# A change to a kernel

A Trainium2 kernel in raw Bass. Each change is traced through the code before it is run; then its result is given, and at the end why.

## The inputs

From the reference program:

~~~python
kernel_name = 'mk_gnn_preln_d4_gnn_r32_743ca8'
~~~

The reference program's inputs, by name, type and shape:

~~~text
x: float32 [625, 512]
src: int32 [20000]
dst: int32 [20000]
edge_type_10: int32 [20000]
edge_weight: float32 [20000]
node_vec1: float32 [625, 1]
L0_gnn_W1: float32 [512, 512]
L0_gnn_b1: float32 [512]
L0_gnn_W2: float32 [512, 512]
L0_gnn_b2: float32 [512]
L1_gnn_W1: float32 [512, 64]
L1_gnn_b1: float32 [64]
L1_gnn_W2: float32 [64, 512]
L1_gnn_b2: float32 [512]
L2_gnn_f_w1: float32 [64, 16]
L2_gnn_f_b1: float32 [16]
L2_gnn_f_w2: float32 [16, 16]
L2_gnn_f_b2: float32 [16]
L2_gnn_s1_w: float32 [4, 16, 512]
L2_gnn_s1_b: float32 [4, 512]
L2_gnn_b1_w: float32 [4, 16, 512]
L2_gnn_b1_b: float32 [4, 512]
L2_gnn_wq: float32 [4, 512, 512]
L2_gnn_bq: float32 [4, 512]
L2_gnn_wk: float32 [4, 512, 512]
L2_gnn_bk: float32 [4, 512]
L2_gnn_wv: float32 [4, 512, 512]
L2_gnn_bv: float32 [4, 512]
L2_gnn_wo: float32 [4, 512, 512]
L2_gnn_bo: float32 [4, 512]
L2_gnn_s2_w: float32 [4, 16, 512]
L2_gnn_s2_b: float32 [4, 512]
L2_gnn_b2_w: float32 [4, 16, 512]
L2_gnn_b2_b: float32 [4, 512]
L2_gnn_m_w1: float32 [4, 512, 512]
L2_gnn_m_b1: float32 [4, 512]
L2_gnn_m_w2: float32 [4, 512, 512]
L2_gnn_m_b2: float32 [4, 512]
L3_gnn_Wq: float32 [2, 512, 512]
L3_gnn_bq: float32 [2, 512]
L3_gnn_Wk: float32 [2, 512, 512]
L3_gnn_bk: float32 [2, 512]
L3_gnn_Wv: float32 [2, 512, 512]
L3_gnn_bv: float32 [2, 512]
L3_gnn_Ws: float32 [2, 512, 512]
L3_gnn_bs: float32 [2, 512]
L3_gnn_W1: float32 [512, 1024]
L3_gnn_b1: float32 [1024]
L3_gnn_W2: float32 [1024, 512]
L3_gnn_b2: float32 [512]
L3_gnn_ln_g: float32 [512]
L3_gnn_ln_b: float32 [512]
~~~

## The kernel

This version passes the check below. Parts that the changes do not touch are left out, as marked.

~~~python
from contextlib import ExitStack
import concourse.bass as bass
import numpy as np
from concourse import mybir
FP32, F32R = mybir.dt.float32, mybir.dt.float32r
BF16, FP16, I32, I16 = mybir.dt.bfloat16, mybir.dt.float16, mybir.dt.int32, mybir.dt.int16
ALU = mybir.AluOpType
ACT = mybir.ActivationFunctionType
N, D, E = 625, 512, 20000
TILES, R = 5, 125
C = D // 128
H2 = 314
# ... lines 13 to 24 left out
ET = E // R
CHUNKS = 5
CT = ET // CHUNKS
PACK = float(1 << 12)
# ... lines 29 to 37 left out
        self.before = list(counts)
# ... lines 39 to 103 left out
lo:t3_1 lo:t3_2 lo:t3_4 lo:t3_3 lo:pv2 lo:pv3 res:o0 st:o0 scl:n2_0 shift:n2_0 res:o1 st:o1 scl:n2_1 res:o2
st:o2 lo:a2_0 shift:n2_1 res:o3 scl:n2_2 shift:n2_2 st:o3 lo:a2_1 scl:n2_3 shift:n2_3 lo:a2_2 res:o4 st:o4
scl:n2_4 shift:n2_4 lo:a2_3 lo:a2_4 lo:f1 lo:f0 lo:f2 lo:f3 res:p0 st:p0 res:p1 st:p1 scl:n1_0 res:p2
shift:n1_0 st:p2 res:p3 lo:a1_0 scl:n1_1 shift:n1_1 st:p3 res:p4 scl:n1_2 shift:n1_2 lo:a1_1 vb:v0 st:p4
# ... lines 108 to 119 left out
spo0 scale:s0_0 ws2 scale:s0_1 spo1 scale:s0_2 spo2 scale:s0_3 scale:s0_4 row1:0 scale:s1_0 row1:1 scale:s1_1
row1:2 row1:3 scale:s1_2 scale:s1_3 row1:4 scale:s1_4 scale:s2_0 scale:s2_1 scale:s2_2 scale:s2_3 spp0
scale:s2_4 spf0 spp1 scale:s3_0 scale:s3_1 scale:s3_2 scale:s3_3 scale:s3_4 spo3 rstd:n2_0 spf1 spp2 rstd:n2_1
rstd:n2_2 spf2 spf3 rstd:n2_3 spp3 row2:0 rstd:n2_4 spv0 row2:1 row2:2 spv1 ws3 spv2 row2:3 rstd:n1_0
rstd:n1_1 spq0 spv3 row2:4 rstd:n1_2 spq1 spq2 rstd:n1_3 rstd:n1_4 spk0 spk1 spq3 spk2 spk3
# ... lines 125 to 157 left out
spw0 spw1 scale:s0_0 scale:s0_1 spw2 scale:s0_2 spw3 scale:s0_3 scale:s0_4 scale:s1_0 scale:s1_1 scale:s1_2
scale:s1_3 scale:s1_4 scale:s2_0 scale:s2_1 scale:s2_2 scale:s2_3 scale:s2_4 scale:s3_0 scale:s3_1 scale:s3_2
scale:s3_3 scale:s3_4 scale:s4_0 scale:s4_1 scale:s4_2 scale:s4_3 scale:s4_4 spq0 spq1 scale:s5_0 scale:s5_1
scale:s5_2 scale:s5_3 spk0 spk1 scale:s5_4 scale:s6_0 spv0 spv1 scale:s6_1 scale:s6_2 scale:s6_3 scale:s6_4
scale:s7_0 scale:s7_1 scale:s7_2 scale:s7_3 scale:s7_4 spv2 spv3 spq2 spq3 spk2 spk3
# ... lines 163 to 169 left out
def build(nc, a, out):
    sizes = dict(res=10240, mask=12576, w0=16384, w1=16384, w2=16384, yt=20480, qk=20096, v=20480,
# ... lines 172 to 193 left out
    res = sb("res", "res", [R, TILES, D])
# ... lines 195 to 203 left out
    rstd = small("rstd", [R, TILES])
    nmr = small("nmr", [R, TILES])
# ... lines 206 to 277 left out
    def split_weights(pool, steps, slot, split_sem, pieces=range(C), cols=D):
        for kk in pieces:
# ... lines 280 to 283 left out
            pool.tensor_tensor(w[slot][1][:, kk, 0:cols], w_raw[slot][:, kk, 0:cols],
                               w[slot][0][:, kk, 0:cols].bitcast(FP32), ALU.subtract).then_inc(split_sem, 1)
    def dve_stats(dve, steps, t, source, stats_done):
        steps.done(dve.bn_stats(stats[:, t, :], source))
        steps.wait(dve)
        own(dve)
        dve.bn_aggr(mv[:, t, :], stats[:, t, :]).then_inc(stats_done, 1)
    def pool_rstd(pool, steps, t, rstd_done):
        own(pool)
        steps.done(pool.tensor_scalar(rstd[:, t:t + 1], mv[:, t, 1:2], EPS, 1.0, ALU.add, ALU.mult))
        steps.wait(pool)
        steps.done(pool.tensor_tensor(rstd[:, t:t + 1], rstd[:, t:t + 1], neg_half[:, :], ALU.pow))
        steps.wait(pool)
        own(pool)
        pool.tensor_scalar(nmr[:, t:t + 1], mv[:, t, 0:1], rstd[:, t:t + 1], -1.0, ALU.mult,
                           ALU.mult).then_inc(rstd_done, 1)
    def act_hi(act, jobs, name, it, out_ap, in_ap, hi_done, bias=0.0):
        jobs.wait_filled(act, name, it)
        act.activation(out_ap, in_ap, ACT.Identity, bias=bias).then_inc(hi_done, 1)
# ... lines 303 to 316 left out
    def dve_scores(dve, jobs, u, it, scale):
# ... lines 318 to 321 left out
        dve.tensor_tensor_reduce(out=halves(prob[:, u % RING_P, :]), in0=wide(s, 0, R),
                                 in1=halves(mask[:, u % TILES, :]), scale=-scale, scalar=1e20, op0=ALU.add,
                                 op1=ALU.min, accum_out=low[:, o:o + 1]).then_inc(jobs.drained[s], 1)
    def act_exp(act, jobs, u, it, exp_done):
        jobs.wait_drained(act, f"s{u // TILES}_{u % TILES}", it)
        o = u % SMALL_RING
        act.activation(prob[:, u % RING_P, :], prob[:, u % RING_P, :], ACT.Exp, bias=low[:, o:o + 1], scale=-1.0,
# ... lines 329 to 347 left out
                           ALU.mult).then_inc(scaled, 1)
    def pt_view(part, t):
        return pt[part][:, :, t_slice(t)]
    cnt = sb("cnt", "p", [R, TILES, W])
    cnt_i = cnt[:].bitcast(I32)
    ids = [sb(n, "rows", [R, ET], I32, skip) for n, skip in (("dst_i", 0), ("src_i", 640))]
    dstf = sb("dstf", "rows", [R, ET], FP32, 1280)
    srcf = sb("srcf", "rows", [R, ET], FP32, 1920)
    srcm = sb("srcm", "rows", [R, ET], FP32, 2560)
    srcv = sb("srcv", "rows", [R, ET], FP32, 3200)
    upper = sb("upper", "rows", [R, ET], FP32, 3840)
    node = sb("node", "qk", [R, W], FP16)
    OH = 8
    oh_d = sb("oh_d", "qk", [R, OH, W], BF16, 1280)
    oh_s = sb("oh_s", "qk", [R, OH, H2], BF16, 1280 + OH * W * 2)
    OHA = (1, 3, 5, 7)
    nsrcm = sb("nsrcm", "rows", [R, ET], FP32, 4480)
    nsrcv = sb("nsrcv", "rows", [R, ET], FP32, 5120)
    away = sb("away", "qk", [R, len(OHA), H2], BF16, 1280 + OH * W * 2 + OH * H2 * 2)
    offset = sb("offset", "pt", [R, 1])
    above = sb("above", "ot", [R, TILES, H2], I16)
    below = sb("below", "ot", [R, TILES, H2], I16, 3200)
    sums = sb("sums", "ot", [R, TILES, W], I16, 6400)
    diagonal_ones = sb("diagonal_ones", "ot", [R, R], I16, 12800)
    above_last = sb("above_last", "ot", [R, TILES, H2], I32, 13056)
    h_pair = pair("h", "yt", [R, TILES, D])
    bi = pair("bi", "pt", [R, TILES, W])
    b2row = sb("b2row", "cond", [R, D])
    w_l1 = [t[:].rearrange("p c n -> p (c n)") for t in (w_raw[2], w[2][0], w[2][1])]
    one_row = sb("one_row", "v", [1, D], FP32, TILES * D * 4 + 3 * W * 4)
    CONST = TILES * D * 4 + 3 * W * 4 + D * 4
    f_w1 = sb("f_w1", "v", [64, COND], FP32, CONST)
    f_w2 = sb("f_w2", "v", [COND + 1, 128], FP32, CONST + 64)
    f_b1 = sb("f_b1", "v", [COND, 1], FP32, CONST + 576)
    freq = sb("freq", "v", [64, 1], FP32, CONST + 592)
    quarter = sb("quarter", "v", [64, 1], FP32, CONST + 608)
    shift = sb("shift", "v", [64, 1], FP32, CONST + 624)
    noise = sb("noise", "res", [64, W])
    angle = sb("angle", "res", [64, W])
    phase = sb("phase", "res", [64, W], FP32, W * 4)
    turns = sb("turns", "res", [64, W], I32, 2 * W * 4)
    emb = sb("emb", "res", [64, W], FP32, 2 * W * 4)
    pre = sb("pre", "res", [COND, W])
    sig = sb("sig", "res", [COND, W], FP32, W * 4)
    act1 = sb("act1", "res", [32, W], FP32, 3 * W * 4)
    def bank(n, cols=H2):
        return ps[n // 2][0:R, 512 * (n % 2):512 * (n % 2) + cols]
    s_ids, s_x0, s_node, s_idf = sem("ids_loaded"), sem("x_loaded"), sem("node_made"), sem("ids_ready")
    s_wl = [sem(f"w{n}_loaded") for n in range(3)]
    s_small = sem("columns_loaded")
    s_oh, s_oha, s_away, s_ohu = sem("onehots_ready"), sem("onehots_of_act_ready"), sem("distances"), sem("onehots_used")
    s_cf = sem("counts_filled")
    s_last, s_fa, s_fd = sem("last_counts_added"), sem("counts_above_as_floats"), sem("counts_below_ready")
    s_above, s_below = sem("counts_above"), sem("counts_below")
    s_added, s_ident = sem("counts_added"), sem("identity_made")
    s_st0, s_rs0, s_hn0, s_hh, s_hl = sem("a_stats"), sem("a_rstd"), sem("a_norm"), sem("a_hhi"), sem("a_hlo")
    s_k, s_fw, s_row1, s_wl1 = sem("constants_and_pads"), sem("c_weights_ready"), sem("b2row_loaded"), sem("l1_w_loaded")
    s_noise, s_wszero, s_wsz = sem("c_noise_loaded"), sem("ws_zeroed"), sem("ws_constant_rows")
# ... lines 406 to 411 stand in the diff
        sp.dma_start(x[:], a["x"].rearrange("(t p) f -> p t f", p=R)).then_inc(s_x0, 16)
        sp.wait_ge(s_x0, 16)
        for n, name in enumerate(("L0_gnn_W1", "L0_gnn_W2")):
            sp.dma_start(w_raw[n][:], a[name].rearrange("(c p) n -> p c n", p=128)).then_inc(s_wl[n], 16)
        with nc.allow_non_contiguous_dma("bias columns"):
            for dst, name, pat in ((b0c, "L0_gnn_b1", 1), (bq2, "L2_gnn_bq", 2), (bk2, "L2_gnn_bk", 2),
                                   (bm2, "L2_gnn_m_b1", 2), (bq3, "L3_gnn_bq", 2), (bk3, "L3_gnn_bk", 2),
                                   (bs3, "L3_gnn_bs", 2), (b1c3, "L3_gnn_b1", 1)):
                src = a[name] if pat == 1 else a[name].rearrange("b n -> (b n)")
                sp.dma_start(dst[:], src.rearrange("(c p) -> p c", p=128)).then_inc(s_small, 16)
            sp.dma_start(b1c[:], a["L1_gnn_b1"].rearrange("(n a) -> n a", a=1)).then_inc(s_small, 16)
            sp.dma_start(f_b1[:], a["L2_gnn_f_b1"].rearrange("(n a) -> n a", a=1)).then_inc(s_fw, 16)
        sp.dma_start(b2row[:], row(a["L0_gnn_b2"])).then_inc(s_row1, 16)
        sp.dma_start(f_w1[:], a["L2_gnn_f_w1"]).then_inc(s_fw, 16)
        sp.dma_start(w_l1[0][:, 0:4 * HID].rearrange("p (c n) -> p c n", c=C),
                     a["L1_gnn_W1"].rearrange("(c p) n -> p c n", p=128)).then_inc(s_wl1, 16)
        sp.dma_start(w_l1[0][0:HID, 4 * HID:4 * HID + D], a["L1_gnn_W2"]).then_inc(s_wl1, 16)
        sp.dma_start(w_l1[0][HID:HID + 1, 4 * HID:4 * HID + D],
                     a["L1_gnn_b2"].rearrange("(a n) -> a n", a=1)).then_inc(s_wl1, 16)
        sp.wait_ge(s_k, 2)
        for quad in range(4):
            cols = slice(32 * quad, 32 * quad + COND)
            sp.dma_start(f_w2[0:COND, cols], a["L2_gnn_f_w2"]).then_inc(s_fw, 16)
            sp.dma_start(f_w2[COND:COND + 1, cols], a["L2_gnn_f_b2"].rearrange("(a n) -> a n", a=1)).then_inc(s_fw, 16)
            sp.dma_start(f_w2[COND:COND + 1, 32 * quad + COND:32 * quad + COND + 2],
                         one_row[:, 0:2]).then_inc(s_fw, 16)
        sp.wait_ge(s_wszero, 1)
        for quad in range(4):
            sp.dma_start(ws_raw[32 * quad + COND + 1:32 * quad + COND + 2, 0, :], one_row[:]).then_inc(s_wsz, 16)
    def count_pool(pool):
        steps = Steps(s_pa)
        pool.iota(node[:], [[1, W]], base=0, channel_multiplier=0,
                  allow_small_or_imprecise_dtypes=True).then_inc(s_node, 1)
        steps.done(pool.memset(ident[:], 0.0))
        steps.wait(pool)
        steps.done(pool.affine_select(out=ident[:], in_=ident[:], compare_op=ALU.not_equal, fill=1.0, base=0,
                                      pattern=[[-1, 128]], channel_multiplier=1))
        steps.done(pool.memset(neg_half[:], -0.5))
        steps.done(pool.memset(offset[:], -0.49))
        steps.done(pool.memset(neg_one[:], -1.0))
        steps.done(pool.memset(one[:], 1.0))
# ... lines 453 to 461 stand in the diff
        for quad in range(2):
            part = slice(32 * quad, 32 * quad + 32)
            steps.done(pool.iota(freq[part, :], [[0, 1]], base=1, channel_multiplier=1,
                                 allow_small_or_imprecise_dtypes=True))
            steps.done(pool.memset(quarter[part, :], 0.25 * quad))
            steps.done(pool.memset(shift[part, :], float(np.pi / 2) * quad))
            steps.wait(pool)
        pool.tensor_scalar(freq[:], freq[:], float(np.float32(2 * np.pi / 16)), 1.0, ALU.mult,
                           ALU.mult).then_inc(s_k, 1)
# ... lines 471 to 480 stand in the diff
            pool.tensor_tensor(cnt_i[:, m, H2:W], cnt_i[:, m, H2:W], above_last[:, m, :], ALU.add).then_inc(s_last, 1)
        pool.wait_ge(s_hl, TILES)
        pool.memset(act1[:], 1.0).then_inc(s_k, 1)
        pool.memset(noise[:, N:W], 0.0).then_inc(s_k, 1)
    def count_dve(dve):
        steps = Steps(s_va)
        dve.wait_ge(s_ids, 32)
        dve.tensor_copy(dstf[:], ids[0][:]).then_inc(s_idf, 1)
        steps.done(dve.tensor_copy(srcf[:], ids[1][:]))
        steps.wait(dve)
        steps.done(dve.tensor_scalar(upper[:], srcf[:], float(H2), None, ALU.is_ge))
        steps.wait(dve)
        dve.tensor_scalar(srcv[:], upper[:], PACK - 1, 1.0, ALU.mult, ALU.add).then_inc(s_idf, 1)
        dve.scalar_tensor_tensor(out=srcm[:], in0=upper[:], scalar=-float(H2), in1=srcf[:], op0=ALU.mult,
                                 op1=ALU.add).then_inc(s_idf, 1)
        dve.wait_ge(s_idf, 3)
        dve.tensor_scalar(nsrcm[:], srcm[:], -1.0, None, ALU.mult).then_inc(s_idf, 1)
        dve.tensor_scalar(nsrcv[:], srcv[:], -1.0, None, ALU.mult).then_inc(s_idf, 1)
        dve.wait_ge(s_node, 1)
        def onehots(tile, o, first):
            if not first:
                dve.wait_ge(s_ohu, tile - OH + 1)
            dve.tensor_scalar(oh_d[:, o, :], node[:], dstf[:, bass.ds(tile, 1)], None,
                              ALU.is_equal).then_inc(s_oh, 1)
            if o not in OHA:
                dve.tensor_scalar(oh_s[:, o, :], node[:, 0:H2], srcm[:, bass.ds(tile, 1)],
                                  srcv[:, bass.ds(tile, 1)], ALU.is_equal, ALU.mult).then_inc(s_oh, 1)
        def unpack(c, m):
            n = c * TILES + m
            dve.wait_ge(s_above, n + 1)
            high, lower = (sums[:, m, H2:W], sums[:, m, 0:H2]) if c == 0 else (above[:, m, :], below[:, m, :])
            if c == CHUNKS - 1:
                high = above_last[:, m, :]
            dve.scalar_tensor_tensor(out=lower, in0=high, scalar=-PACK, in1=bank(n % 8), op0=ALU.mult,
                                     op1=ALU.add).then_inc(s_below, 1)
        def add(c):
            dve.wait_ge(s_below, (c + 1) * TILES)
            if c == 0:
                dve.wait_ge(s_ident, 1)
                steps.done(dve.tensor_copy(diagonal_ones[:], ident[0:R, 0:R]))
                steps.wait(dve)
                for m in range(TILES):
                    here = sums[:, m, t_slice(m)]
                    ins = dve.tensor_tensor(here, here, diagonal_ones[:], ALU.add)
            else:
                dve.wait_ge(s_added, c)
                steps.done(dve.tensor_tensor(sums[:, :, 0:H2], sums[:, :, 0:H2], below[:], ALU.add))
# ... lines 528 to 533 stand in the diff
                if c > 0 and o == TILES - 1:
                    for m in range(TILES):
# ... lines 536 to 554 stand in the diff
                unpack(CHUNKS - 1, m)
            if m > 0:
                dve.wait_ge(s_below, (CHUNKS - 1) * TILES + m)
                dve.tensor_tensor(cnt[:, m - 1, 0:H2], sums[:, m - 1, 0:H2], below[:, m - 1, :],
                                  ALU.add).then_inc(s_fd, 1)
    def count_act(act):
# ... lines 561 to 566 stand in the diff
                if c > 1:
                    act.wait_ge(s_added, c)
                high = above[:, m, :] if c else sums[:, m, H2:W]
                if c == CHUNKS - 1:
                    high = above_last[:, m, :]
                act.activation(high, bank(n % 8), ACT.Identity, bias=offset[:, 0:1],
                               scale=1 / PACK).then_inc(s_above, 1)
        def onehots(c, j, first=False, which=range(len(OHA))):
            for n in which:
                o = OHA[n]
                tile, nth = j * OH + (c * CT + o), j * len(OHA) + (c * (CT // OH) * len(OHA) + n)
                if not first:
                    act.wait_ge(s_oha, nth - len(OHA) + 1)
                act.activation(away[:, n, :], node[:, 0:H2], ACT.Abs,
                               bias=nsrcm[:, bass.ds(tile, 1)]).then_inc(s_away, 1)
                act.wait_ge(s_away, nth + 1)
                if not first:
                    act.wait_ge(s_ohu, tile - OH + 1)
                act.activation(oh_s[:, o, :], away[:, n, :], ACT.Relu, bias=srcv[:, bass.ds(tile, 1)],
                               scale=nsrcv[:, bass.ds(tile, 1)]).then_inc(s_oha, 1)
        for c in range(CHUNKS):
            onehots(c, 0, c == 0, range(2))
            if c > 0:
# ... lines 590 to 607 stand in the diff
            act.activation(cnt[:, m, H2:W], cnt_i[:, m, H2:W], ACT.Copy).then_inc(s_fa, 1)
    def count_pe(pe):
        before = [sum(1 if p in OHA else 2 for p in range(o + 1)) for o in range(OH)]
        by_act = [sum(p in OHA for p in range(o + 1)) for o in range(OH)]
        GROUPS = CT // OH
        def ready(c, j, o):
            pe.wait_ge(s_oh, j * before[-1] + (c * GROUPS * before[-1] + before[o]))
            if by_act[o]:
                pe.wait_ge(s_oha, j * by_act[-1] + (c * GROUPS * by_act[-1] + by_act[o]))
        def count(c, o, m, start=False, stop=False):
            return pe.matmul(bank((c * TILES + m) % 8), oh_d[:, o, t_slice(m)], oh_s[:, o, :], start=start, stop=stop)
        def edge_tile(c, j, o, stop=False):
            ready(c, j, o)
            for m in range(TILES):
                ins = count(c, o, m, stop=stop)
            ins.then_inc(s_ohu, 1)
        for c in range(CHUNKS):
            FREE = range(3) if c else range(TILES)
            for o in range(2):
                ready(c, 0, o)
                for m in FREE:
                    ins = count(c, o, m, start=o == 0)
            if c > 0:
                pe.wait_ge(s_below, (c + 1) * TILES - 8)
                for o in range(2):
                    for m in range(3, TILES):
                        ins = count(c, o, m, start=o == 0)
            ins.then_inc(s_ohu, 2)
            for o in range(2, OH):
                edge_tile(c, 0, o)
            with pe.Fori(1, GROUPS - 1) as j:
                for o in range(OH):
                    edge_tile(c, j, o)
            if c < CHUNKS - 1:
                for o in range(OH):
                    edge_tile(c, GROUPS - 1, o, o == OH - 1)
                pe.wait_ge(s_ohu, (c + 1) * CT)
                pe.sem_inc(s_cf, TILES)
            else:
                for m in range(TILES):
                    for o in range(OH):
                        if m == 0:
                            ready(c, GROUPS - 1, o)
                        ins = count(c, o, m, stop=o == OH - 1)
                    ins.then_inc(s_cf, 1)
    ai_hi = sb("ai_hi", "ot", [R, TILES, W], F32R)
    ai_lo = sb("ai_lo", "ot", [R, 3, W], F32R, TILES * W * 4)
    ai_lo2 = sb("ai_lo2", "v", [R, 2, W], F32R, TILES * D * 4)
    def ai(part, t):
        return ai_hi[:, t, :] if part == 0 else ai_lo[:, t, :] if t < 3 else ai_lo2[:, t - 3, :]
    agg = pair("agg", "qk", [128, C, W])
    ft = pair("ft", "yt", [128, C, W])
    scratch = [sb("scratch0", "v", [R, W], FP32, TILES * D * 4 + 2 * W * 4), sb("scratch1", "rows", [R, W])]
    ht1 = pair("ht1", "qk", [128, C, W])
    ONES = HID + 1
    EARLY, LATE = TILES - 1, N - 256
    r_t = sb("r_t", "pt", [HID, W], FP32, TILES * W * 4)
    r_nat = [sb(f"r_nat_{p}", "pt", [R, TILES, ONES], F32R, (TILES + 1 + n) * W * 4) for n, p in enumerate(("hi", "lo"))]
# ... lines 666 to 672 left out
    entry_names = [r_jobs.get(n, n) for n in begun([n for n in ENTRY_PE if n not in ("ga.1", "ga.2")])]
# ... lines 674 to 698 left out
    def split_ws(pool, steps):
# ... lines 700 to 702 left out
        steps.done(pool.tensor_tensor(ws[64:128], ws_raw[64:128], ws[64:128].bitcast(FP32), ALU.subtract))
# ... lines 704 to 707 left out
    def entry_sp(sp):
        load_ws(sp, 1, 0)
        sp.wait_ge(s_hl, TILES)
# ... lines 711 to 725 left out
    def entry_pool(pool, first):
        steps = Steps(s_p1)
        def split(part_in, high, lower, done):
# ... lines 729 to 731 left out
            pool.tensor_tensor(lower, part_in, high.bitcast(FP32), ALU.subtract).then_inc(done, 1)
        for op in ENTRY_POOL:
# ... lines 734 to 740 left out
            elif kind[:2] == "xb":
                if t == 0:
                    pool.wait_ge(s_row1, 16)
                    pool.wait_ge(s_hn0, TILES)
                pool.tensor_tensor(x[:, t, :], x[:, t, :], b2row[:], ALU.add).then_inc(s_xb1, 1)
            elif kind[:2] == "dg":
                entry.wait_drained(pool, f"b{t}")
                diagonal = mask[:, t, t_slice(t)]
                pool.tensor_tensor(diagonal, diagonal, ident[0:R, 0:R], ALU.subtract).then_inc(s_dg, 1)
# ... lines 750 to 768 left out
            elif kind == "rd":
                pool.wait_ge(s_st1, (TILES if name[0] == "p" else 0) + t + 1)
                pool_rstd(pool, steps, t, s_rs1)
            elif kind == "rd2":
                pool.wait_ge(s_sq, t + 1)
                own(pool)
                mean, variance = mv[:, t, 0:1], rstd[:, t:t + 1]
# ... lines 776 to 779 left out
                steps.done(pool.tensor_tensor(nmr[:, t:t + 1], mean, mean, ALU.mult))
                steps.wait(pool)
                steps.done(pool.tensor_tensor(variance, variance, nmr[:, t:t + 1], ALU.subtract))
# ... lines 783 to 788 left out
    def entry_act(act):
        steps = Steps(s_as)
        def hi(out_ap, in_ap):
            act.activation(out_ap, in_ap, ACT.Copy).then_inc(s_h1, 1)
        def five(ap, t):
            return ap[:, t, 0:N].rearrange("p (a b) -> p a b", a=TILES)
        for op in ENTRY_ACT:
# ... lines 796 to 800 left out
            elif kind == "mk":
                s = entry.at[name][0]
                act.wait_ge(s_l1, e_lo1.index(name) + 1)
                act.activation(five(mask, t), blocks(s, TILES, R), ACT.Copy).then_inc(entry.drained[s], 1)
# ... lines 805 to 810 left out
            elif kind == "pre":
                s = entry.wait_filled(act, "c1")
                act.activation(halves(pre[:]), wide(s, 0, COND), ACT.Identity,
                               bias=f_b1[:, 0:1]).then_inc(entry.drained[s], 1)
            elif kind == "exp":
                entry.wait_drained(act, "c1")
                act.activation(sig[:], pre[:], ACT.Exp, scale=-1.0).then_inc(s_cond, 1)
            elif kind[:2] == "mx":
# ... lines 819 to 822 left out
                steps.done(act.activation(logs, counts, ACT.Relu, bias=neg_one[:, 0:1]))
                steps.done(act.activation(counts, counts, ACT.Relu, bias=far[:, 0:1], scale=NOEDGE))
                steps.wait(act)
                act.activation(logs, logs, ACT.Ln, bias=one[:, 0:1]).then_inc(s_mx, 1)
            elif kind == "hi" and name[0] == "f":
# ... lines 828 to 830 left out
                steps.done(act.activation(wide(s), wide(s), ACT.Relu, bias=b0c[:, t:t + 1]))
                steps.wait(act)
                hi(halves(ft[0][:, t, :]), wide(s))
            elif kind == "hc":
                s = entry.wait_filled(act, "c2")
                act.wait_ge(s_xb1, TILES)
                act.activation(halves(cond[:]), wide(s), ACT.Copy).then_inc(s_cond, 1)
            elif kind == "nm":
                act.wait_ge(s_rs1, (TILES if name[0] == "p" else 0) + t + 1)
                sums = dict(accum_out=total[:, t:t + 1]) if name[0] == "p" else {}
                act.activation(res[:, t, :], x[:, t, :], ACT.Relu, bias=nmr[:, t:t + 1], scale=rstd[:, t:t + 1],
                               **sums).then_inc(s_hn1, 1)
            elif kind == "sq":
                act.wait_ge(s_hn1, TILES + t + 1)
                act.activation(y1[:], res[:, t, :], ACT.Square, accum_out=squares[:, t:t + 1]).then_inc(s_sq, 1)
# ... lines 846 to 848 left out
            elif kind == "rl":
                s = entry.at["r"][0]
                if name == "A":
                    act.wait_ge(s_rt, 1)
                    act.activation(r_t[:, 0:EARLY * R], ps[s][0:HID, 0:EARLY * R], ACT.Relu, bias=b1c[:, 0:1]).then_inc(s_rt, 1)
                else:
                    entry.wait_filled(act, "r")
                    act.activation(r_t[:, EARLY * R:N], ps[s][0:HID, 512 + EARLY * R - LATE:512 + N - LATE], ACT.Relu,
                                   bias=b1c[:, 0:1]).then_inc(entry.drained[s], 1)
# ... lines 858 to 874 left out
            elif kind[:2] == "tm":
                s = entry.wait_filled(act, f"m{t}")
                act.activation(five(mask3, t), blocks(s, TILES, R), ACT.Copy,
                               scale=SCALE3 / SCALE2).then_inc(entry.drained[s], 1)
# ... lines 879 to 885 left out
    def entry_dve(dve, first):
        steps = Steps(s_v1)
        def five(ap, t):
            return ap[:, t, 0:N].rearrange("p (a b) -> p a b", a=TILES)
        def lo(name, out_ap, in_ap, hi_ap, done):
            dve.wait_ge(s_h1, e_hi.index(name) + 1)
            dve.tensor_tensor(out_ap, in_ap, hi_ap.bitcast(FP32), ALU.subtract).then_inc(done, 1)
        for op in ENTRY_DVE:
# ... lines 894 to 924 left out
            elif kind[:2] == "mf":
                dve.wait_ge(s_mx, t + 1)
                dve.scalar_tensor_tensor(out=mask[:, t, :], in0=scratch[t % 2][:], scalar=SCALE2, in1=mask[:, t, :],
                                         op0=ALU.mult, op1=ALU.subtract).then_inc(s_m, 1)
            elif kind == "lo" and name[0] == "f":
                lo(name, halves(ft[1][:, t, :]), wide(s), halves(ft[0][:, t, :]), entry.drained[s])
            elif kind == "lc":
                s = entry.at["c2"][0]
                dve.wait_ge(s_cond, 5)
                steps.done(dve.tensor_tensor(halves(cond[32:64, :]), wide(s, 32, 64),
                                             halves(cond[32:64, :].bitcast(FP32)), ALU.subtract))
                steps.wait(dve)
                dve.tensor_tensor(halves(cond[96:128, :]), wide(s, 96, 128), halves(cond[96:128, :].bitcast(FP32)),
                                  ALU.subtract).then_inc(entry.drained[s], 1)
# ... lines 939 to 943 left out
            elif kind == "st":
                entry.wait_drained(dve, name)
                dve_stats(dve, steps, t, x[:, t, :], s_st1)
# ... lines 947 to 970 left out
    def entry_pe(pe, modulation, norm_transposes, v_tile):
# ... lines 972 to 998 left out
        for op in ENTRY_PE:
            name, _, piece = op.partition(".")
            kind, parts = name[0], (int(piece),) if piece else (0, 1)
# ... lines 1002 to 1016 left out
            elif kind == "g" and name != "ga":
                if t == 0 and 0 in parts:
                    pe.wait_ge(s_hl, TILES)
                for half in parts:
                    pe_wide(pe, entry, name, 0, lambda i, kk: h_pair[i][:, kk, t * 128:(t + 1) * 128],
# ... lines 1022 to 1053 left out
            elif kind == "y":
                pe.wait_ge(s_hn1, t + 1)
                pe_transposes(pe, entry, name, 0, lambda b: res[:, t, b * 128:(b + 1) * 128], C, R, 128)
# ... lines 1057 to 1164 left out
    def body(eng, run):
        with eng.Fori(0, BLOCKS - 1) as it:
# ... lines 1167 to 1207 left out
    def pool_rstd_only(pool, steps, count, t):
        pool.wait_ge(s_st, count + (t + 1))
        own(pool)
        steps.done(pool.tensor_scalar(rstd[:, t:t + 1], mv[:, t, 1:2], EPS, 1.0, ALU.add, ALU.mult))
        steps.wait(pool)
        own(pool)
        pool.tensor_tensor(rstd[:, t:t + 1], rstd[:, t:t + 1], neg_half[:, :], ALU.pow).then_inc(s_rs, 1)
    def middle_pool(pool):
# ... lines 1216 to 1218 left out
        def weights(steps, n, it, loads, pieces=range(C)):
# ... lines 1220 to 1222 left out
        def run(it, jobs, at, more):
            steps = loop if more else last
            steps.body(it if more else 0)
            def add_row(n, t, done):
                pool.wait_ge(s_rows[n], it * 16 + 16)
                pool.tensor_tensor(res[:, t, :], res[:, t, :], rows[n][:], ALU.add).then_inc(done, 1)
            for op in LOOP_POOL:
# ... lines 1230 to 1232 left out
                if kind == "scale":
# ... lines 1234 to 1239 left out
                elif kind == "rstd":
# ... lines 1241 to 1253 left out
            else:
                pool.wait_ge(s_x, 16)
                for t in range(TILES):
                    pool.wait_ge(s_xb2, it * TILES + t + 1)
                    pool.tensor_tensor(res[:, t, :], res[:, t, :], xe[:, t, :], ALU.add).then_inc(s_xin, 1)
# ... lines 1259 to 1261 left out
                for t in range(TILES):
                    pool.wait_ge(s_st, norm_count(1, BLOCKS) + t + 1)
                    pool_rstd(pool, steps, t, s_rs)
# ... lines 1265 to 1270 left out
    def add_residual(dve, jobs, at, name, t):
        s = jobs.wait_filled(dve, name, at)
        dve.tensor_tensor(res[:, t, :], ps[s][0:R, 0:D], res[:, t, :], ALU.add).then_inc(jobs.drained[s], 1)
    def scale_part(dve, jobs, at, name, t, count, s_y):
# ... lines 1275 to 1278 left out
        s_y.done(dve.scalar_tensor_tensor(out=y0[:, t % 2, :], in0=res[:, t, :], scalar=mv[:, t, 0:1], in1=ps[s][0:R, 0:D],
                                          op0=ALU.subtract, op1=ALU.mult))
    def shift_part(dve, jobs, at, name, t, count, s_y):
# ... lines 1282 to 1286 left out
        dve.scalar_tensor_tensor(out=y2[:, t % 2, :], in0=y0[:, t % 2, :], scalar=rstd[:, t:t + 1], in1=ps[s][0:R, D:2 * D],
                                 op0=ALU.mult, op1=ALU.add).then_inc(jobs.drained[s], 1)
    def norm_lo(dve, jobs, at, name, t, count):
        dve.wait_ge(s_hi, count)
        s = jobs.at[name][0]
        dve.tensor_tensor(yt[1][:, :, t_slice(t)], blocks(s, C), yt[0][:, :, t_slice(t)].bitcast(FP32),
                          ALU.subtract).then_inc(jobs.drained[s], 1)
    def e_lo(dve, t):
        dve.wait_ge(s_eh, t + 1)
        s = last_jobs.at[f"e{t}"][0]
        dve.tensor_tensor(yt[1][:, :, t_slice(t)], blocks(s, C), yt[0][:, :, t_slice(t)].bitcast(FP32),
                          ALU.subtract).then_inc(last_jobs.drained[s], 1)
# ... lines 1299 to 1304 left out
    def v_lo3(dve, layer, t):
        dve.wait_ge(s_vh3, layer * TILES + t + 1)
        dve.tensor_tensor(vs_lo(t), by_head(xn[:, t % 2, :]), vs_hi(t).bitcast(FP32),
                          ALU.subtract).then_inc(s_vd3, 1)
# ... lines 1309 to 1314 left out
    def v_lo(dve, block, t):
        dve.wait_ge(s_vh, block * TILES + t + 1)
        dve.tensor_tensor(v[1][:, t, :], vtmp[:, t % 2, :], v[0][:, t, :].bitcast(FP32),
                          ALU.subtract).then_inc(s_vd, 1)
    def middle_dve(dve):
# ... lines 1320 to 1324 left out
        def run(it, jobs, at, more):
# ... lines 1326 to 1330 left out
            for op in LOOP_DVE:
# ... lines 1332 to 1335 left out
                if kind == "sc":
# ... lines 1337 to 1340 left out
                    dve.tensor_tensor_reduce(out=halves(prob[:, u % RING_P, :]), in0=wide(s, 0, R),
                                             in1=halves(mask[:, u % TILES, :]), scale=-1 / SCALE2, scalar=1e20,
# ... lines 1343 to 1346 left out
                elif kind == "lo" and name[0] == "t":
                    s = wait_hi(name)
                    dve.tensor_tensor(pt_view(1, t), blocks(s, TILES, R), pt_view(0, t).bitcast(FP32),
                                      ALU.subtract).then_inc(jobs.drained[s], 1)
                elif kind == "lo" and name[0] in "qk":
                    s = wait_hi(name)
                    buf, bias = (q, bq2) if name[0] == "q" else (k, bk2)
                    dve.scalar_tensor_tensor(out=halves(buf[t % 2][1][:]), in0=wide(s),
                                             scalar=bias[:, bass.ds(it * C + t, 1)],
                                             in1=halves(buf[t % 2][0][:]).bitcast(FP32), op0=ALU.add,
                                             op1=ALU.subtract).then_inc(jobs.drained[s], 1)
                elif kind == "lo" and name[0] == "p":
                    s = wait_hi(name)
                    dve.tensor_tensor(halves(ot[1][:, t, :]), wide(s), halves(ot[0][:, t, :]).bitcast(FP32),
                                      ALU.subtract).then_inc(jobs.drained[s], 1)
                elif kind == "lo" and name[0] == "a":
                    norm_lo(dve, jobs, at, name, t, hi_count(name, it))
                elif kind == "lo":
                    s = jobs.at[name][0]
                    dve.wait_ge(s_fh, it * C + f_order.index(name) + 1)
                    dve.tensor_tensor(halves(ht[1][:, t, :]), wide(s), halves(ht[0][:, t, :]).bitcast(FP32),
                                      ALU.subtract).then_inc(jobs.drained[s], 1)
# ... lines 1369 to 1372 left out
                elif kind == "res":
# ... lines 1374 to 1378 left out
                elif kind == "st":
                    jobs.wait_drained(dve, name, at)
                    dve_stats(dve, steps, t, res[:, t, :], s_st)
# ... lines 1382 to 1389 left out
            if not more:
                for name in ended(last_steps[last_steps.index("p0.0"):]):
                    t = int(name[1])
                    if name[0] == "p":
# ... lines 1394 to 1396 left out
                        dve_stats(dve, steps, t, res[:, t, :], s_st)
                    elif name[0] == "e":
                        e_lo(dve, t)
                        dve.wait_ge(s_hn, t + 1)
                        dve.tensor_tensor(res[:, t, :], res[:, t, :], xe[:, t, :], ALU.add).then_inc(s_sum, 1)
# ... lines 1402 to 1409 left out
    def v_hi3(act, jobs, layer, t):
        jobs.wait_drained(act, f"v{t}")
        act.activation(vs_hi(t), by_head(xn[:, t % 2, :]), ACT.Copy).then_inc(s_vh3, 1)
    def v_hi(act, jobs, at, block, t):
# ... lines 1414 to 1416 left out
        act.activation(v[0][:, t, :], vtmp[:, t % 2, :], ACT.Copy).then_inc(s_vh, 1)
    def middle_act(act):
        entry_act(act)
        def run(it, jobs, at, more):
            for op in LOOP_ACT:
# ... lines 1422 to 1425 left out
                if kind == "exp":
# ... lines 1427 to 1429 left out
                    act.activation(prob[:, u % RING_P, :], prob[:, u % RING_P, :], ACT.Exp, bias=low[:, o:o + 1],
                                   scale=-1.0, accum_out=denom[:, o:o + 1]).then_inc(s_ex, 1)
                elif kind == "relu":
                    jobs.wait_filled(act, name, at)
                    act.activation(wide(s), wide(s), ACT.Relu, bias=bm2[:, bass.ds(it * C + t, 1)]).then_inc(s_fr, 1)
                elif kind == "vh":
                    v_hi(act, jobs, at, it + 1, t)
                elif name[0] == "f":
                    act.wait_ge(s_fr, it * C + f_order.index(name) + 1)
                    act.activation(halves(ht[0][:, t, :]), wide(s), ACT.Copy).then_inc(s_fh, 1)
                elif name[0] in "qk":
                    buf, bias = (q, bq2) if name[0] == "q" else (k, bk2)
                    act_hi(act, jobs, name, at, halves(buf[t % 2][0][:]), wide(s), s_hi, bias[:, bass.ds(it * C + t, 1)])
# ... lines 1443 to 1449 left out
        for name in ("N0", "N1", "e0", "N2", "e1", "N3", "e2", "N4", "e3", "v0", "e4", "v1", "v2", "v3", "v4"):
            t = int(name[1])
            if name[0] == "N":
                act.wait_ge(s_rs, norm_count(1, BLOCKS) + t + 1)
                act.activation(xe[:, t, :], res[:, t, :], ACT.Relu, bias=nmr[:, t:t + 1],
                               scale=rstd[:, t:t + 1]).then_inc(s_hn, 1)
            elif name[0] == "e":
                s = last_jobs.wait_filled(act, name)
                act.activation(enc[:, :, t_slice(t)], blocks(s, C), ACT.Copy).then_inc(s_enc, 1)
                act.activation(yt[0][:, :, t_slice(t)], blocks(s, C), ACT.Copy).then_inc(s_eh, 1)
            else:
                v_hi3(act, last_jobs, 0, t)
    def middle_pe(pe):
# ... lines 1463 to 1506 left out
        def run(it, jobs, at, more):
            for name in loop_steps if more else last_steps:
                name, _, piece = name.partition(".")
                kind, parts = name[0], (int(piece),) if piece else (0, 1)
# ... lines 1511 to 1604 left out
    left = LAYER_POOL[LAYER_POOL.index(f"scale:s{HEADS3 - 1}_{TILES - 1}") + 1:]
    left.sort(key=lambda op: "qkv".index(op[2]))
    def layers_pool(pool):
        steps = Steps(s_pt)
        for it in range(LAYERS):
            for op in LAYER_POOL:
                if it + 1 == LAYERS and op in left:
                    continue
                if op[:5] == "scale":
# ... lines 1614 to 1623 left out
    def layers_dve(dve):
        steps = Steps(s_vt)
        for it, jobs in enumerate(layer_jobs):
            def wait_hi(name):
                dve.wait_ge(s_hi3, it * len(hi_order3) + hi_order3.index(name) + 1)
            for op in LAYER_DVE:
# ... lines 1630 to 1637 left out
                elif kind == "lo" and name[0] == "t":
                    wait_hi(name)
                    t, s = int(name[3]), jobs.at[name][0]
                    dve.tensor_tensor(pt_view(1, t), blocks(s, TILES, R), pt_view(0, t).bitcast(FP32),
                                      ALU.subtract).then_inc(jobs.drained[s], 1)
                elif kind == "lo":
# ... lines 1644 to 1647 left out
                    if name[0] == "q":
                        high, lower, l0, bias = qd[c % 2][odd], ql[c % 2][odd], p0, bq3
                    else:
                        high, lower, l0, bias = kd[c % 2][odd], kd[c % 2][odd], 64 - p0, bk3
                    dve.scalar_tensor_tensor(out=halves(lower[l0:l0 + 64, :]), in0=wide(s, p0, p1),
                                             scalar=bias[p0:p1, b:b + 1], in1=halves(high[p0:p1, :]).bitcast(FP32),
                                             op0=ALU.add, op1=ALU.subtract).then_inc(jobs.drained[s] if odd else s_even, 1)
# ... lines 1655 to 1673 left out
                elif kind == "xl":
                    c = int(name)
                    dve.wait_ge(s_xh, it * C + c + 1)
                    dve.tensor_tensor(yt[1][:, c, :], acc[:, c, :], yt[0][:, c, :].bitcast(FP32),
                                      ALU.subtract).then_inc(s_xt, 1)
# ... lines 1679 to 1682 left out
    def layers_act(act):
        for it, jobs in enumerate(layer_jobs):
            for op in LAYER_ACT:
# ... lines 1686 to 1692 left out
                elif kind == "hi":
                    c, odd = int(name[1]), int(name[2] == "o")
                    p0, p1 = 64 * odd, 64 * odd + 64
                    buf, bias = (qd, bq3) if name[0] == "q" else (kd, bk3)
                    act_hi(act, jobs, name[:2], 0, halves(buf[c % 2][odd][p0:p1, :]), wide(jobs.at[name[:2]][0], p0, p1),
                           s_hi3, bias[p0:p1, it * C + c:it * C + c + 1])
                elif kind == "du":
# ... lines 1700 to 1702 left out
                    act.activation(high[64 - 64 * odd:128 - 64 * odd, :], high[64 * odd:64 * odd + 64, :].bitcast(FP32),
                                   ACT.Copy).then_inc(s_du, 1)
                elif it + 1 == LAYERS:
                    continue
                elif kind == "xh":
# ... lines 1708 to 1712 left out
                    act.activation(yt[0][:, c, :], acc[:, c, :], ACT.Copy).then_inc(s_xh, 1)
                else:
                    v_hi3(act, jobs, it + 1, int(name[1]))
    def layers_pe(pe):
        for it, jobs in enumerate(layer_jobs):
# ... lines 1718 to 1732 left out
            for name in LAYER_PE:
                name, _, piece = name.partition(".")
                kind, parts = name[0], (int(piece),) if piece else (0, 1)
# ... lines 1736 to 1797 left out
    def final_sp(sp):
        for t in range(TILES):
            sp.wait_ge(z_o, t + 1)
            sp.dma_start(out[t * R:(t + 1) * R, :], res[:, t, :]).then_inc(z_out, 16)
        sp.wait_ge(z_out, 16 * TILES)
    def final_pool(pool):
        steps = Steps(z_pd)
        def rstd_of(t, count):
            pool.wait_ge(z_st, count + 1)
            steps.done(pool.tensor_scalar(rstd[:, t:t + 1], mv[:, t, 1:2], EPS, 1.0, ALU.add, ALU.mult))
            steps.wait(pool)
            own(pool)
            pool.tensor_tensor(rstd[:, t:t + 1], rstd[:, t:t + 1], neg_half[:, :], ALU.pow).then_inc(z_rs, 1)
# ... lines 1811 to 1813 left out
        for t in range(TILES):
            rstd_of(t, t)
# ... lines 1816 to 1821 left out
        for t in range(TILES):
            final_jobs.wait_filled(pool, f"a{t}")
            pool.tensor_tensor(nrm[:, t, :], nrm[:, t, :], rows[0][:], ALU.add).then_inc(z_nb, 1)
            pool.tensor_tensor(res[:, t, :], res[:, t, :], rows[2][:], ALU.add).then_inc(z_xs, 1)
        for t in range(TILES):
            rstd_of(t, TILES + t)
    def final_dve(dve):
        steps = Steps(z_vd)
        def scaled(t, source):
            dve.scalar_tensor_tensor(out=yg[:, t % 2, :], in0=source, scalar=mv[:, t, 0:1], in1=rows[1][:],
                                     op0=ALU.subtract, op1=ALU.mult).then_inc(z_y, 1)
        def lo_t(t):
            dve.wait_ge(z_hi, t + 1)
            s = final_jobs.at[f"a{t}"][0]
            dve.tensor_tensor(yt[1][:, :, t_slice(t)], blocks(s, C), yt[0][:, :, t_slice(t)].bitcast(FP32),
                              ALU.subtract).then_inc(final_jobs.drained[s], 1)
        def first_norm(t):
            s = final_jobs.at[f"n{t}"][0]
            dve.wait_ge(z_st, t + 1)
            dve.scalar_tensor_tensor(out=yg[:, t % 2, :], in0=ps[s][0:R, 0:D], scalar=mv[:, t, 0:1], in1=rows[1][:],
                                     op0=ALU.subtract, op1=ALU.mult).then_inc(final_jobs.drained[s], 1)
        def first_shift(t):
            final_jobs.wait_drained(dve, f"n{t}")
            dve.wait_ge(z_rs, t + 1)
            dve.scalar_tensor_tensor(out=nrm[:, t, :], in0=yg[:, t % 2, :], scalar=rstd[:, t:t + 1], in1=rows[2][:],
# ... lines 1847 to 1849 left out
        for t in range(TILES):
            s = final_jobs.wait_filled(dve, f"n{t}")
            own(dve)
            dve_stats(dve, steps, t, ps[s][0:R, 0:D], z_st)
# ... lines 1854 to 1861 left out
        for c in range(F):
            s = final_jobs.at[f"f{c}"][0]
            dve.wait_ge(z_fh, c + 1)
            dve.tensor_tensor(halves(ut[1][:, c, :]), wide(s), halves(ut[0][:, c, :]).bitcast(FP32),
                              ALU.subtract).then_inc(final_jobs.drained[s], 1)
        for t in range(TILES):
# ... lines 1868 to 1871 left out
            dve_stats(dve, steps, t, nrm[:, t, :], z_st)
# ... lines 1873 to 1875 left out
            dve.scalar_tensor_tensor(out=yg[:, t % 2, :], in0=nrm[:, t, :], scalar=mv[:, t, 0:1], in1=rows[1][:],
                                     op0=ALU.subtract, op1=ALU.mult).then_inc(z_y, 1)
# ... lines 1878 to 1880 left out
            dve.scalar_tensor_tensor(out=res[:, t, :], in0=yg[:, t % 2, :], scalar=rstd[:, t:t + 1], in1=res[:, t, :],
                                     op0=ALU.mult, op1=ALU.add).then_inc(z_o, 1)
    def final_act(act):
        def hi_t(t):
            act_hi(act, final_jobs, f"a{t}", 0, yt[0][:, :, t_slice(t)], blocks(final_jobs.at[f"a{t}"][0], C), z_hi)
        def relu(c):
            s = final_jobs.wait_filled(act, f"f{c}")
            act.activation(wide(s), wide(s), ACT.Relu, bias=b1c3[:, c:c + 1]).then_inc(z_fr, 1)
            act.wait_ge(z_fr, c + 1)
            act.activation(halves(ut[0][:, c, :]), wide(s), ACT.Copy).then_inc(z_fh, 1)
# ... lines 1891 to 1894 left out
    def final_pe(pe):
        for name in final_steps:
            name, _, piece = name.partition(".")
            kind, parts = name[0], (int(piece),) if piece else (0, 1)
# ... lines 1899 to 1981 left out
~~~

## The check

Each version is built for the chip and then run in the instruction-level simulator with its race detector on. The run must end, and the outputs must be finite and agree with the reference within bounds. A version can fail by a data race, a semaphore race, a deadlock, NaN or inf, wrong values, a read of memory that it has not written, or a refusal by the build. The simulator fills memory that was never written with NaN and refuses most reads of bytes that still belong to an earlier tile.

## Change 1, to the kernel above

~~~diff
--- before.py
+++ after.py
@@ -406,6 +406,8 @@
     s_wsl, s_wss = sem("ws_loaded"), sem("ws_split")
     s_pa, s_va = sem("a_pool_steps"), sem("a_dve_steps")
     s_ws0 = [sem(f"l0_w{n}_split") for n in range(3)]
+    NORM_AT = {1: (0, 1), 2: (2, 3), 3: (4,)}
+    LOW_AT = {2: (0,), 3: (1, 2), CHUNKS: (3, 4)}
     def count_sp(sp):
         sp.dma_start(ids[0][:], a["dst"].rearrange("(p t) -> p t", t=ET)).then_inc(s_ids, 16)
         sp.dma_start(ids[1][:], a["src"].rearrange("(p t) -> p t", t=ET)).then_inc(s_ids, 16)
@@ -453,9 +455,6 @@
         steps.done(pool.memset(far[:], -NOEDGE))
         steps.wait(pool)
         pool.sem_inc(s_ident, 1)
-        for t in range(TILES):
-            pool.wait_ge(s_st0, t + 1)
-            pool_rstd(pool, steps, t, s_rs0)
         pool.memset(one_row[:], 1.0).then_inc(s_k, 1)
         pool.memset(f_w2[:], 0.0).then_inc(s_k, 1)
         pool.memset(ws_raw[:], 0.0).then_inc(s_wszero, 1)
@@ -471,10 +470,26 @@
         pool.memset(mask[:, :, N:W], 0.0).then_inc(s_k, 1)
         for part in bi:
             pool.memset(part[:, :, N:W].bitcast(FP32), 0.0).then_inc(s_k, 1)
-        for n in range(2 * C):
+        def piece(n):
             pool.wait_ge(s_ohu, 40 + 14 * n)
             pool.wait_ge(s_wl[n // C], 16)
             split_weights(pool, steps, n // C, s_ws0[n // C], [n % C])
+        def rstd_of(t):
+            pool.wait_ge(s_st0, t + 1)
+            pool_rstd(pool, steps, t, s_rs0)
+        piece(0)
+        for t in NORM_AT[1]:
+            rstd_of(t)
+        piece(1)
+        piece(2)
+        for t in NORM_AT[2]:
+            rstd_of(t)
+        piece(3)
+        piece(4)
+        for t in NORM_AT[3]:
+            rstd_of(t)
+        for n in range(5, 2 * C):
+            piece(n)
         pool.wait_ge(s_added, CHUNKS - 1)
         for m in range(TILES):
             pool.wait_ge(s_above, (CHUNKS - 1) * TILES + m + 1)
@@ -528,6 +543,10 @@
                 total = cnt_i[:, :, H2:W] if c == CHUNKS - 2 else sums[:, :, H2:W]
                 ins = dve.tensor_tensor(total, sums[:, :, H2:W], above[:], ALU.add)
             ins.then_inc(s_added, 1)
+        def low_part(t):
+            dve.wait_ge(s_hh, t + 1)
+            dve.tensor_tensor(h_pair[1][:, t, :], res[:, t, :], h_pair[0][:, t, :].bitcast(FP32),
+                              ALU.subtract).then_inc(s_hl, 1)
         for c in range(CHUNKS):
             for o in range(OH):
                 onehots(c * CT + o, o, c == 0)
@@ -536,19 +555,21 @@
                         unpack(c - 1, m)
             for o in range(OH):
                 onehots(c * CT + OH + o, o, False)
-                if c == 0 and o >= OH - TILES:
-                    if o == OH - TILES:
+                norms = NORM_AT.get(c, ())
+                if o >= OH - len(norms):
+                    t = norms[o - OH + len(norms)]
+                    if t == 0:
                         dve.wait_ge(s_x0, 16)
-                    dve_stats(dve, steps, o + TILES - OH, x[:, o + TILES - OH, :], s_st0)
+                    dve_stats(dve, steps, t, x[:, t, :], s_st0)
             if c > 0:
                 add(c - 1)
+            for t in LOW_AT.get(c, ()):
+                low_part(t)
             with dve.Fori(2, CT // OH) as j:
                 for o in range(OH):
                     onehots(j * OH + (c * CT + o), o, False)
-        for t in range(TILES):
-            dve.wait_ge(s_hh, t + 1)
-            dve.tensor_tensor(h_pair[1][:, t, :], res[:, t, :], h_pair[0][:, t, :].bitcast(FP32),
-                              ALU.subtract).then_inc(s_hl, 1)
+        for t in LOW_AT[CHUNKS]:
+            low_part(t)
         dve.wait_ge(s_added, CHUNKS - 1)
         for m in range(TILES + 1):
             if m < TILES:
@@ -561,6 +582,8 @@
         act.wait_ge(s_idf, 5)
         act.wait_ge(s_node, 1)
         def move(c):
+            if c == 0:
+                act.wait_ge(s_ident, 1)
             for m in range(TILES):
                 n = c * TILES + m
                 act.wait_ge(s_cf, n + 1 if c == CHUNKS - 1 else (c + 1) * TILES)
@@ -590,18 +613,14 @@
                 move(c - 1)
             onehots(c, 0, c == 0, range(2, len(OHA)))
             onehots(c, 1)
-            if c == 0:
-                onehots(c, 2)
-                for t in range(TILES):
-                    act.wait_ge(s_rs0, t + 1)
-                    act.activation(res[:, t, :], x[:, t, :], ACT.Relu, bias=nmr[:, t:t + 1],
-                                   scale=rstd[:, t:t + 1]).then_inc(s_hn0, 1)
-                    act.wait_ge(s_hn0, t + 1)
-                    act.activation(h_pair[0][:, t, :], res[:, t, :], ACT.Copy).then_inc(s_hh, 1)
-                onehots(c, 3)
-            else:
-                with act.Fori(2, CT // OH) as j:
-                    onehots(c, j)
+            onehots(c, 2)
+            for t in NORM_AT.get(c, ()):
+                act.wait_ge(s_rs0, t + 1)
+                act.activation(res[:, t, :], x[:, t, :], ACT.Relu, bias=nmr[:, t:t + 1],
+                               scale=rstd[:, t:t + 1]).then_inc(s_hn0, 1)
+                act.wait_ge(s_hn0, t + 1)
+                act.activation(h_pair[0][:, t, :], res[:, t, :], ACT.Copy).then_inc(s_hh, 1)
+            onehots(c, 3)
         move(CHUNKS - 1)
         for m in range(TILES):
             act.wait_ge(s_last, m + 1)
~~~

### Trace

1. The hunks in order.
   - New dicts `NORM_AT` and `LOW_AT`.
   - `count_pool`: the block of five `pool_rstd` calls before `memset(one_row)` is removed. The eight weight pieces become `piece(n)`, with `rstd_of(t)` between them (`s_ohu`, `s_wl`, `s_st0`, `s_rs0`).
   - `count_dve`: `low_part(t)` is added (`res`, `h_pair`, `s_hh`, `s_hl`). Statistics move from chunk 0 to chunks 1 to 3, low parts to chunks 2, 3 and the end.
   - `count_act`: `move(0)` waits on `s_ident`. The norms move to chunks 1 to 3, and the `Fori(2, 4)` of chunks 1 to 4 is unrolled.

2. Sizes: ET = 160, CT = 32, GROUPS = 4, OH = 8. `NORM_AT` covers tiles 0 to 4 once: chunk 1 has 0,1; chunk 2 has 2,3; chunk 3 has 4. `LOW_AT` covers 0; 1,2; 3,4. Its key 5 never equals a loop `c`, so the last pair runs only in the tail. No tile is doubled or lost, and `s_st0`, `s_rs0`, `s_hn0`, `s_hh` and `s_hl` each still total 5.

3. DVE index: `if o >= OH - len(norms)`, `t = norms[o - OH + len(norms)]`. In chunks 0 and 4 the tuple is empty, so o >= 8 is false. Chunk 1: o = 6 gives t = 0, o = 7 gives t = 1. Chunk 2: 2 and 3. Chunk 3: o = 7 gives 4. The wait on `s_x0` is met at t = 0, ahead of every DVE read of `x`. Order is 0 to 4, so `s_st0 >= t + 1` names the right tile.

4. ACT unrolling: `onehots(c, 2)` and `onehots(c, 3)` give tiles c*32+16 to c*32+31 at the OHA positions. nth = 16c + 4j + n, so chunk 4, j = 3, n = 3 gives 79, and the total is 80. PE waits on `s_oha` up to 16*4 + 3*4 + 4 = 80. The counts agree, and the slot waits (`nth - 3`, `tile - 7`) are the same formulas.

5. Can chunk 1 lock up? ACT stops after group 2 (tiles up to 55) at `s_rs0 >= 1`. Pool first needs `piece(0)`: `s_ohu >= 40`, i.e. chunk 1's group 0. PE there needs `s_below >= 2`. DVE runs `unpack(0, m)` after position 4 of group 0, on `s_above`, from `move(0)`, which ACT issues before its group 1. `move(0)` needs `s_cf >= 5`, reached after `s_ohu >= 32`. Position 4 of DVE's group 0 is tile 36 and needs `s_ohu >= 29`, so PE reaches 40. DVE statistics 0 and 1 follow tiles 46 and 47, which need ohu 39 and 40. Pool then supplies `s_rs0` 1 and 2 and ACT moves on. No cycle.

6. Chunk 2: Pool's `piece(1)` wants 54 and `piece(2)` 68 before `rstd_of(2)`. ACT stands at `s_rs0 >= 3` only after issuing tiles up to 87. PE needs `s_below >= 7`, given by `unpack(1, 0)` and `unpack(1, 1)` after `move(1)`. So 68 is reached, statistics 2 and 3 come by tile 79, and `s_rs0` reaches 4. DVE's `low_part(0)` needs `s_hh >= 1`, which ACT issued in chunk 1. It blocks nothing upstream.

7. Chunk 3: `piece(3)` wants 82. `piece(4)` wants 96, all of chunk 2, which ACT can finish once `s_rs0` is 4. Then `rstd_of(4)` needs `s_st0 >= 5`, produced by tile 103. ACT waits on it after its tile 119. `low_part(1)` and `low_part(2)` need `s_hh >= 3`, done in ACT's chunk 2. The remaining pieces 5 to 7 wait for 110, 124 and 138, below 160. `s_wl` is filled by SP with no dependence on Pool's new order. The tail's low parts 3 and 4 need `s_hh` 5, issued in chunk 3. No deadlock anywhere.

8. Which orders did the deleted early Pool block and ACT wait give? ACT's old chunk-0 wait on `s_rs0` also ordered Pool's `memset(offset[:], -0.49)` before `move(0)`, which reads `bias=offset[:, 0:1]`. Is that read now loose? `s_ident` is raised after `steps.wait(pool)`, which follows that memset's `steps.done`, and the new wait on `s_ident` stands before the first `move` activation. Later moves inherit it. The `far`, `one` and `neg_one` memsets lie before the same increment.

9. Pool's memsets of `one_row`, `f_w2`, `ws_raw` and the pads now run without first waiting for DVE statistics. `one_row` and `f_w2` sit in `v` beyond byte 17776. The `bi` pad starts at column 625, away from `offset` at byte 0 of `pt`. SP's wait `s_k >= 2` is met by the same two in-order Pool memsets. Printed count-phase users of `rows`, `qk`, `ot` and `p` do not meet them. The placement of `ws_raw` and `x` is left out; `x` stays live through the entry phase beside the weights.

10. Do the later norm writes hit someone? `res` holds `noise`, `act1` and others. Pool writes those only after `pool.wait_ge(s_hl, TILES)`, and `entry_sp` waits on the same value at its start. `h_pair` in `yt` has no printed count-phase neighbour. Each part is 10240 bytes, 20480 together, the size of `yt`. `low_part` reads `res[:, t]` after `s_hh`. ACT raised that only behind `s_hn0 >= t + 1`, so both `res` and the high part have landed.

11. Statistics registers: `mv`, `rstd` and `nmr` use column t only, and the DVE to Pool to ACT chain by `s_st0` and `s_rs0` is intact. Pool's `x + b2row` waits `s_hn0 >= 5`, which covers all reads of `x` here. The `Steps` counters on `s_va` and `s_pa` advance in issue order, and no `done` sits inside a `Fori`. Body of `own` and `Steps` is largely left out; calls keep the same shape. DVE's new two-input instruction starts both inputs at partition 0, so the Trainium skill's hang rule on different quadrants does not apply.

12. PSUM: bank numbers and the `s_below` waits are untouched. The reuse of banks 0 to 2 of each chunk is still covered by DVE issuing later groups only after `add`. The values computed are the same operations in another order in time.

13. Weighing: every new wait has a producer that precedes it without a loop, and each tile appears once. The riskiest access is `move(0)` reading `offset` after the incidental order through `s_rs0` is gone; `act.wait_ge(s_ident, 1)` closes it. The remaining doubt is in left-out buffer placements. The forecast is that the version passes.

Verdict before the run: it passes the check (chance of passing: 88 in 100).

### Result

The version passed the check. It also gave the right result on a Trainium2 chip.

## Why change 1 passed

A near version failed with a data race:

~~~text
RaceCondition: Single-core race (core 0)
READ(offset_128) without proper synchronization with prior op WRITE(offset_128) which is Pool instruction #10, but this READ is only synchronized with Pool instructions through #6.
Prior Instruction I-466 :  PL Memset out=[dt.float32@offset_128_set:[[1, 125], [1, 1]]] mode=Const constant=3204112712  update:S[a_pool_steps]++1
Current Instruction I-5607 : ACT Activation wait:S[counts_filled]>=5 out=[dt.int16@sums_131_set+314:[[3140, 125], [1, 314]]] in=[dt.float32@ps0_set:[[1024, 125], [1, 314]], dt.float32@offset_128_set:[[1, 125], [1, 1]], 0.000244140625, 0] func=ActivationFunctionType.Identity  update:S[counts_above]++1
~~~

From that version to this one:

~~~diff
--- before.py
+++ after.py
@@ -583,4 +583,6 @@
         act.wait_ge(s_node, 1)
         def move(c):
+            if c == 0:
+                act.wait_ge(s_ident, 1)
             for m in range(TILES):
                 n = c * TILES + m
~~~

The place most easily broken is `bias=offset[:, 0:1]` in `move(0)`. Pool writes it with `pool.memset(offset[:], -0.49)`. In the kernel before change 1 ACT waited on `s_rs0` in chunk 0, and Pool raised `s_rs0` only in `pool_rstd`, after the `steps.wait(pool)` that follows this memset. That wait for statistics therefore also ordered the bias read. With `NORM_AT` starting at chunk 1, the first `s_rs0` wait comes after `move(0)`, and that order is lost.

The new `act.wait_ge(s_ident, 1)` restores it: `pool.sem_inc(s_ident, 1)` stands after the same `steps.wait(pool)`, and later moves follow on the same ACT queue.

The near version lacks only those two lines. Its message names the pair: the Pool memset of `offset_128` (I-466, Pool #10) and the ACT activation waiting `counts_filled>=5` (I-5607), synchronized with Pool only through #6. The output `sums_131_set+314` is `sums[:, m, H2:W]` at c = 0, m = 0. The rule, that a cross-engine read needs proper synchronization with the write, is in the message, and the Trainium skill describes the engines as unsynchronized. The near version on a chip: not run.

The trace in hindsight. Step 8 decided it: it found the order lost with the chunk-0 `s_rs0` wait and closed it with `s_ident`, which the near version's message confirms. One step is false. Step 7 says `s_st0 >= 5` is "produced by tile 103"; the statistics of tile 4 follow o = 7 of the second group of chunk 3, which is 96 + 8 + 7 = 111. The absence of a cycle survives, since ACT issues its one-hots up to tile 119 before it waits on `s_rs0 >= 5`. Step 9 left the placement of `ws_raw` and `x` open, and step 11 the bodies of `own` and `Steps`; the simulator pass settles for this version that no race or deadlock was reported there. The chip result shows only a right output.

To carry over. When waits are moved later on an engine, list every earlier write they also ordered, constants such as a bias column included, and find for each the semaphore that still covers its first read.
